# A change to a kernel

A Trainium2 kernel in raw Bass. Each change is traced through the code before it is run; then its result is given, and at the end why.

## The inputs

From the reference program:

~~~python
kernel_name = 'mk_xattn_ffn_d4_seqx_r8_612d60'
~~~

The reference program's inputs, by name, type and shape:

~~~text
x: float32 [8, 128, 128]
ctx_1024: float32 [8, 128, 128]
L0_xattn_wq_w: float32 [128, 128]
L0_xattn_wq_b: float32 [128]
L0_xattn_wk_w: float32 [128, 128]
L0_xattn_wk_b: float32 [128]
L0_xattn_wv_w: float32 [128, 128]
L0_xattn_wv_b: float32 [128]
L0_xattn_wo_w: float32 [128, 128]
L0_xattn_wo_b: float32 [128]
L0_ffn_Wg: float32 [128, 8]
L0_ffn_gamma: float32 [8, 128]
L0_ffn_beta: float32 [8, 128]
L0_ffn_W1: float32 [8, 128, 512]
L0_ffn_b1: float32 [8, 512]
L0_ffn_W2: float32 [8, 512, 128]
L0_ffn_b2: float32 [8, 128]
L1_xattn_Wk: float32 [128, 128]
L1_xattn_bk: float32 [128]
L1_xattn_Wv: float32 [128, 128]
L1_xattn_bv: float32 [128]
L1_xattn_Wq: float32 [16, 128, 128]
L1_xattn_bq: float32 [16, 128]
L1_xattn_Wo: float32 [2048, 128]
L1_xattn_bo: float32 [128]
L1_xattn_Wg: float32 [128, 512]
L1_xattn_bg: float32 [512]
L1_xattn_Wl: float32 [128, 512]
L1_xattn_bl: float32 [512]
L1_xattn_Wm: float32 [512, 128]
L1_xattn_bm: float32 [128]
L1_xattn_g1: float32 [128]
L1_xattn_b1: float32 [128]
L1_xattn_g2: float32 [128]
L1_xattn_b2: float32 [128]
L1_ffn_Wg: float32 [128, 16]
L1_ffn_bg: float32 [16]
L1_ffn_bias: float32 [16]
L1_ffn_W1: float32 [16, 128, 256]
L1_ffn_b1: float32 [16, 256]
L1_ffn_W2: float32 [16, 256, 128]
L1_ffn_b2: float32 [16, 128]
L2_xattn_Wq: float32 [128, 128]
L2_xattn_bq: float32 [128]
L2_xattn_Wk: float32 [128, 128]
L2_xattn_bk: float32 [128]
L2_xattn_Wv: float32 [128, 128]
L2_xattn_bv: float32 [128]
L2_xattn_Wo: float32 [128, 128]
L2_xattn_bo: float32 [128]
L2_ffn_router_w: float32 [8, 128]
L2_ffn_w_gate: float32 [8, 128, 512]
L2_ffn_w_up: float32 [8, 128, 512]
L2_ffn_w_down: float32 [8, 512, 128]
L3_xattn_w_sim: float32 [384]
L3_xattn_b_sim: float32 [1]
L3_xattn_W_qv: float32 [512, 128]
L3_xattn_b_qv: float32 [128]
L3_ffn_router_w: float32 [8, 128]
L3_ffn_router_b: float32 [8]
L3_ffn_w1: float32 [8, 128, 512]
L3_ffn_b1: float32 [8, 512]
L3_ffn_w2: float32 [8, 512, 128]
L3_ffn_b2: float32 [8, 128]
L3_ffn_gamma: float32 [128]
L3_ffn_beta: float32 [128]
~~~

## The kernel

This version passes the check below. Parts that the changes do not touch are left out, as marked.

~~~python
import concourse.bass as bass
from concourse import mybir
from contextlib import ExitStack
NB, P, D = 8, 128, 128
T = NB * P
H = 16
DH = D // H
E0, F0 = 8, 512
E1, F1 = 16, 256
E2, F2 = 8, 512
F3 = 512
FM = 512
# ... lines 13 to 15 left out
COLS, ROWS, SQS = {}, {}, {}
def _place(table, names):
    at = 0
# ... lines 19 to 31 left out
    for step in range(groups):
# ... lines 33 to 38 left out
    for stage, n, back in stages(order, groups, True, False):
# ... lines 40 to 46 left out
    for stage, n, back in stages(order, groups, False, True):
# ... lines 48 to 51 left out
        self.eng, self.sem, self.n = eng, sem, 0
    def one(self):
        self.n += 1
        return 1
# ... lines 56 to 60 left out
def build(nc, x_in, ctx_in, ctxT_in, cols_in, rows_in, sq_in, w0_in, w1q_in, w1o_in, w1m_in, w1_in,
# ... lines 62 to 69 left out
    with ctx:
        def sb(name, shape, dt=F32):
            return ctx.enter_context(nc.sbuf_tensor(name, shape, dt))
        def sem(name):
            return ctx.enter_context(nc.semaphore(name))
# ... lines 75 to 89 left out
        h_hi = sb("hidden_hi", [P, 8, 512], F32R)
        h_lo = sb("hidden_lo", [P, 8, 512], F32R)
        scratch = sb("scratch", [P, 10, 512])
        hT_all = sb("hidden", [P, 2, 4, 512])
# ... lines 94 to 111 left out
        w_in = sb("weights_in", [P, 1024])
        w_hi = sb("weights_in_hi", [P, 2, 1024], F32R)
# ... lines 114 to 117 left out
        cw_wide = scratch[:, 0:4, :].rearrange("p (s a) t -> p s (a t)", s=2)
        h_full = hT_all[:, :, :, :].rearrange("p a c t -> p (a c) t")
        h_hi32 = h_hi[:, :, :].bitcast(F32)
# ... lines 121 to 171 left out
        def col(name, i=0, n=1):
            at = COLS[name][0] + i
            return cols[:, bass.ds(at, n)] if not isinstance(at, int) else cols[:, at:at + n]
# ... lines 175 to 183 left out
        bank = [banks[i // 2][:, i % 2, :] for i in range(8)]
# ... lines 185 to 197 left out
        w_in_loaded = sem("w_in_loaded")
# ... lines 199 to 265 left out
        input_hi_ready = sem("input_hi_ready")
        w_in_ready = [sem("w_in_ready0"), sem("w_in_ready1")]
        w_in_free = [sem("w_in_free0"), sem("w_in_free1")]
        w_out_free = [sem("w_out_free0"), sem("w_out_free1")]
        y_done = sem("y_done")
        y_free = sem("y_free")
# ... lines 272 to 277 stand in the diff
        lo_ready_pool = sem("lo_ready_pool")
        outputs_done = sem("outputs_done")
        outputs_read = sem("outputs_read")
        w2_rounded = sem("w2_rounded")
        w2_split = sem("w2_split")
        cw_turned = sem("cw_turned")
        cw_rows_ready = sem("cw_rows_ready")
        cw_stored = sem("cw_stored")
        cw_wide_loaded = [sem("cw_wide_loaded0"), sem("cw_wide_loaded1")]
# ... lines 287 to 318 left out
        class FFN:
            def __init__(self, experts, width, gated, first, bias, up_bias):
                self.E, self.FC, self.gated = experts, width // P, gated
                self.first, self.bias, self.up_bias = first, bias, up_bias
            def w1(self, part, sub, fc):
                return part[:, sub, fc * P:(fc + 1) * P]
            def up(self, part, sub, fc):
                at = self.FC * P + fc * P
                return part[:, sub, at:at + P]
            def w2(self, sub, fc):
                return w_out[:, sub, fc * D:(fc + 1) * D]
            def in_columns(self):
                return (2 if self.gated else 1) * self.FC * P
            def columns(self):
                return self.in_columns() + self.FC * D
            def hidden_bank(self, n, k):
                return k % 3 if self.gated else (self.FC * n + k) % 4
# ... lines 336 to 338 left out
                return 6 + n % 2 if self.gated else 4 + n
        ffn0 = FFN(E0, F0, False, ACT.Relu, "b1_0", None)
        mlp1 = FFN(1, FM, True, ACT.Relu, "bg1", "bl1")
        class Experts(FFN):
            def __init__(self, experts, width, gated, first, bias, before, cw_rows):
                super().__init__(experts, width, gated, first, bias, None)
# ... lines 345 to 383 stand in the diff
                return self.at["read"] + step + 1
            def split_count(self, e):
                return self.at["w2"] + e - 1
            def wide_count(self, e):
                return 16 * (self.at["wide"] + e // 2)
        cw_rows1 = nc.dram_tensor("cw_rows1", [E1, T], F32).ap()
        cw_rows2 = nc.dram_tensor("cw_rows2", [E2, T], F32).ap()
        ffn1 = Experts(E1, F1, False, ACT.Relu, "b1_1", None, cw_rows1)
        ffn2 = Experts(E2, F2, True, ACT.Silu, None, ffn1, cw_rows2)
        ffn3 = FFN(1, F3, False, ACT.Relu, "b1_3", None)
        def halves(eng, order, f, close, between={}, before_last=None, after_first=None):
            groups, iterations = (2, 1) if f.E == 1 else (4, f.E // 2)
            last = order[-1][0]
            for stage, n, back in stages(order, groups, True, False):
# ... lines 398 to 403 left out
            if iterations > 1:
                with eng.Fori(1, iterations) as i:
                    for stage, n, back in stages(order, groups, True, True):
# ... lines 407 to 414 left out
        def _(sp):
            sp.dma_start(x[:, :, :], x_in).then_inc(x_loaded, 16)
            sp.dma_start(ctxT[:, :], ctxT_in).then_inc(ctx_loaded, 16)
            first = SQS["wk1"][0]
            sp.dma_start(sq[:, 0:first], sq_in[:, 0:first]).then_inc(sq_loaded, 16)
            sp.dma_start(cols[:, :], cols_in).then_inc(cols_loaded, 16)
            sp.dma_start(rows[:, :], rows_in.broadcast_to([P, ROWS["end"]])).then_inc(rows_loaded, 16)
            sp.dma_start(sq[:, first:SQS["end"]], sq_in[:, first:SQS["end"]]).then_inc(sq_rest_loaded, 16)
            sp.dma_start(b2_0[:, :], b2_0_in).then_inc(b2_loaded, 16)
            sp.dma_start(b2_1[:, :], b2_1_in).then_inc(b2_loaded, 16)
            sp.sem_inc(w_loaded_free, 1)
            for sub in range(2):
                sp.sem_inc(w_out_free[sub], 1)
            def load_weights(source, f, sub):
                cut, end = f.in_columns(), f.columns()
                sp.wait_ge(w_loaded_free, 1)
                sp.sem_inc(w_loaded_free, -1)
                sp.dma_start(w_in[:, 0:cut], source[:, 0:cut]).then_inc(w_in_loaded, 16)
                sp.wait_ge(w_out_free[sub], 1)
                sp.sem_inc(w_out_free[sub], -1)
                sp.dma_start(w_out[:, sub, 0:end - cut], source[:, cut:end]).then_inc(w_out_loaded[sub], 16)
            def load_experts(source, f):
                with sp.Fori(0, f.E // 2) as i:
                    for sub in range(2):
                        load_weights(source[bass.ds(2 * i + sub, 1), :, :]
                                     .rearrange("e p n -> p (e n)"), f, sub)
            def load_mixed(source, f):
                cut, end = f.in_columns(), f.columns()
                def load_first(e):
                    sp.wait_ge(w_loaded_free, 1)
                    sp.sem_inc(w_loaded_free, -1)
                    sp.dma_start(w_in[:, 0:cut], source[e, :, 0:cut]).then_inc(w_in_loaded, 16)
                def load_second(e):
                    if e < 2:
                        sp.wait_ge(w_out_free[e], 1)
                        sp.sem_inc(w_out_free[e], -1)
                    elif e < 4:
                        sp.wait_ge(outputs_done, f.outputs_count(2 * e - 3))
                    else:
                        sp.wait_ge(w2_split, f.split_count(e - 2))
                    sp.dma_start(w_out[:, e % 2, 0:end - cut], source[e, :, cut:end])\
# ... lines 456 to 462 stand in the diff
                    load_first(e)
                    load_second(e)
                load_first(2)
                load_first(3)
                load_second(2)
                sp.wait_ge(cw_rows_ready, f.at["turned"] + 2)
                sp.dma_start(f.cw_rows, cwT[0:f.E, :]).then_inc(cw_stored, 16)
                sp.wait_ge(cw_stored, 16)
                sp.sem_inc(cw_stored, -16)
# ... lines 472 to 474 left out
                for e in range(4, f.E):
# ... lines 476 to 479 left out
            sp.dma_start(wq1[:, :, :], w1q_in).then_inc(w1_attn_loaded, 16)
            sp.dma_start(wo1[:, :, :], w1o_in).then_inc(w1_attn_loaded, 16)
            load_weights(w1m_in, mlp1, 0)
            load_mixed(w1_in, ffn1)
            sp.dma_start(ctx_tok[:, :, :], ctx_in).then_inc(ctx_tok_loaded, 16)
            load_mixed(w2_in, ffn2)
            load_weights(w3_in, ffn3, 0)
            for half in range(2):
                sp.wait_ge(result_ready, 1)
                sp.sem_inc(result_ready, -1)
                four = slice(4 * half, 4 * half + 4)
                sp.dma_start(out[:, four, :], x[:, four, :]).then_inc(store_done, 16)
            sp.wait_ge(store_done, 32)
        @block.gpsimd
        def _(pool):
# ... lines 495 to 532 left out
            def narrow_attention(prune):
                pool.wait_ge(qkv_ready_pool, 1)
                pool.sem_inc(qkv_ready_pool, -1)
                def spread_queries_keys(it, n):
# ... lines 537 to 550 left out
                    pool.tensor_tensor(q_b_lo[:, at, :], qT[:, tok], q_b_hi[:, at, :],
                                       ALU.subtract).then_inc(st.sem, st.one())
# ... lines 553 to 598 left out
            def split_weights(f, sub):
                n = slice(0, f.in_columns())
                pool.wait_ge(w_in_loaded, 16)
                pool.sem_inc(w_in_loaded, -16)
                pool.wait_ge(w_in_free[sub], 1)
                pool.sem_inc(w_in_free[sub], -1)
                pool.tensor_scalar(w_hi[:, sub, n], w_in[:, n], 1.0, None, ALU.mult)\
                    .then_inc(st.sem, st.one())
                pool.wait_ge(st.sem, st.n)
                pool.tensor_tensor(w_lo[:, sub, n], w_in[:, n], w_hi[:, sub, n], ALU.subtract)\
                    .then_inc(st.sem, st.one())
                pool.wait_ge(st.sem, st.n)
                pool.sem_inc(w_in_ready[sub], 1)
                pool.sem_inc(w_loaded_free, 1)
                st.close()
# ... lines 614 to 625 stand in the diff
                    pool.sem_inc(w_in_ready[e % 2], 1)
                    pool.sem_inc(w_loaded_free, 1)
                def split_second(e):
                    n = slice(0, f.FC * D)
                    pool.wait_ge(w2_rounded, f.split_count(e))
                    pool.tensor_tensor(w2_lo[:, e % 2, n], w_out[:, e % 2, n], w2_hi[:, e % 2, n], ALU.subtract)\
                        .then_inc(w2_split, 1)
# ... lines 633 to 656 stand in the diff
                pool.sem_inc(rows_wanted, -1)
                pool.tensor_tensor(mv[:, :, :], xm[:, :, :], row_b("bm1"), ALU.add).then_inc(rows_added, 1)
                pool.tensor_tensor(x[:, :, :], x[:, :, :], row_b("be2"), ALU.add).then_inc(rows_added, 1)
            def split_other_experts(f):
                split_weights(f, 1)
                with pool.Fori(1, f.E // 2):
                    for sub in range(2):
                        split_weights(f, sub)
            def wide_attention():
                def self_products(it, n):
# ... lines 667 to 669 left out
                    pool.tensor_tensor(qmk[:, n % 2, :, :], qh[:, n % 2, :, :],
                                       qT[:, tok][:, None, :].broadcast_to([P, 4, P]), ALU.mult)\
                        .then_inc(qmk_ready, 1)
                def self_values(it, n):
                    pool.wait_ge(self_w_ready, 1)
                    pool.sem_inc(self_w_ready, -1)
                    pool.tensor_tensor(mva[:, n % 2, :, :],
                                       mv[:, bass.ds(2 * it + n // 4, 1), :].broadcast_to([P, 4, D]),
                                       self_w[:, n % 2, :, None].broadcast_to([P, 4, D]), ALU.mult)\
# ... lines 679 to 707 left out
        def _(act):
            st = Steps(act, act_steps)
            def evacuate_transposed(dst, also=(), split=False, at=0):
                for half in range(2):
                    act.wait_ge(transposed, 1)
                    act.sem_inc(transposed, -1)
                    tokens = slice(half * 512, (half + 1) * 512)
                    act.activation(dst[:, tokens], bank[at + half][:, :], ACT.Copy).then_inc(st.sem, st.one())
# ... lines 716 to 725 left out
            def enter_halves(f):
                def take(half):
                    act.wait_ge(transposed, 1)
                    act.sem_inc(transposed, -1)
                    tokens = slice(half * 512, (half + 1) * 512)
                    source = bank[f.output_bank(half)][:, :]
                    act.activation(in_hi[:, 0, tokens], source, ACT.Copy).then_inc(st.sem, st.one())
                    act.activation(xnT[:, tokens], source, ACT.Copy).then_inc(st.sem, st.one())
# ... lines 734 to 738 left out
            def narrow_attention(prune):
                def exps(it, n):
                    act.wait_ge(neg_max_ready, 1)
                    act.sem_inc(neg_max_ready, -1)
                    for i in range(8):
                        h = 8 * (n % 2) + i
                        act.activation(prob[:, n // 2 % 2, h, :], b8(n % 3)[:, i, :], ACT.Exp,
                                       bias=neg_max8[:, n % 4, i:i + 1],
# ... lines 747 to 765 left out
            def wide_attention():
# ... lines 767 to 771 left out
                def copy_headsT(it, n):
                    act.wait_ge(headsT_done, 1)
                    act.sem_inc(headsT_done, -1)
                    act.activation(headsT[:, n % 2, :, :], b4(5), ACT.Copy).then_inc(headsT_ready, 1)
# ... lines 776 to 794 left out
            def ffn(f, enter=True):
                tokens_in = enter_halves(f) if enter else None
                def hidden(i, n):
                    half, e = n % 2, 2 * i + n // 2
                    for fc in range(f.FC):
# ... lines 800 to 803 left out
                        kw = {"bias": col(f.bias, e * f.FC + fc)} if f.bias else {}
                        act.activation(hT[:, half, fc, :], bank[f.hidden_bank(n, fc)][:, :], f.first, **kw)\
# ... lines 806 to 808 left out
                order = [(hidden, range(4), 0)]
                halves(act, order, f, st.close, {2: router_exp} if f.E > 1 else {})
            def mixed(f):
                tokens_in = enter_halves(f)
                def first_layer(s, fc):
                    e, j = s // 2, f.slot(s, fc)
                    if s >= f.ring:
                        act.wait_ge(outputs_done, f.outputs_count(s - f.ring))
                    act.wait_ge(hidden_done, f.hidden_count(s, fc))
                    kw = {"bias": col(f.bias, e * f.FC + fc)} if f.bias else {}
                    act.activation(h_full[:, j, :], bank[f.hidden_bank(s, fc)][:, :], f.first, **kw)\
                        .then_inc(first_ready, 1)
# ... lines 821 to 829 stand in the diff
                    act.sem_inc(w_out_loaded[e % 2], -16)
                    if e >= 4:
                        act.wait_ge(outputs_done, f.outputs_count(2 * e - 3))
                    act.activation(w2_hi[:, e % 2, n], w_out[:, e % 2, n], ACT.Copy).then_inc(w2_rounded, 1)
                def copy_weights():
                    for half in range(2):
                        act.wait_ge(cw_turned, f.at["turned"] + half + 1)
                        act.activation(cwT[0:f.E, half * 512:(half + 1) * 512],
                                       bank[f.turned[half]][0:f.E, :], ACT.Copy).then_inc(cw_rows_ready, 1)
                for s in range(f.plain):
                    if s == 2:
                        router_exp()
                    for fc in range(f.FC):
# ... lines 843 to 866 stand in the diff
                    act.wait_ge(outputs_done, f.outputs_count(f.steps - 2 + half))
                    act.activation(y_feat[:, 4 * half:4 * half + 4, :], b4(f.sums[half]), ACT.Copy)\
                        .then_inc(sums_ready, 1)
            act.wait_ge(cols_loaded, 16)
            evacuate_transposed(xnT)
# ... lines 872 to 883 left out
            for g in range(2):
                act.wait_ge(x3_neg, 1)
                act.sem_inc(x3_neg, -1)
                for i in range(4):
                    b = 4 * g + i
                    act.activation(prob[:, 0, b, :], b4(g)[:, i, :], ACT.Exp,
                                   bias=neg_max[:, g, i:i + 1], accum_out=z[:, 0, b:b + 1])\
# ... lines 891 to 901 left out
        def _(pe):
# ... lines 903 to 922 left out
            def split_products(o, left, right, start, stop):
                mm(o, left(LOW), right(HIGH), start=start, stop=False)
                mm(o, left(HIGH), right(LOW), start=False, stop=False)
                return mm(o, left(HIGH), right(HIGH), start=False, stop=stop)
# ... lines 927 to 1103 left out
            def ffn(f, b2=None, source=None, router=None):
                def hidden(i, n):
                    first = isinstance(i, int) and i == 0
# ... lines 1107 to 1119 left out
                    tokens = slice(half * 512, (half + 1) * 512)
                    for fc in range(f.FC):
# ... lines 1122 to 1127 left out
                        at_bank = f.hidden_bank(n, fc)
# ... lines 1129 to 1137 left out
                def output(i, n):
# ... lines 1139 to 1146 left out
                    for t in range(4):
                        tokens = slice(t * P, (t + 1) * P)
# ... lines 1149 to 1155 left out
                def routing():
# ... lines 1157 to 1159 left out
                    if router is not None:
                        route(router, f.E, xnT)
                halves(pe, [(hidden, range(4), 0), (output, range(4), 1)], f, lambda: None, {0: routing},
                       (lambda: bias_products(b2, f.E)) if b2 else None,
                       (lambda: turn_weights(f.E)) if b2 else None)
                pe.wait_ge(y_free, y_banks)
                pe.sem_inc(y_free, -y_banks)
            def mixed(f, b2, source, router):
                def hidden(s):
                    sub, half = s // 2 % 2, s % 2
                    if s == 0:
                        transpose_half(0, source, f.output_bank(0))
                    if s == 1 and f.FC == 2:
                        transpose_half(1, source, f.output_bank(1))
                    if half == 0:
                        pe.wait_ge(w_in_ready[sub], 1)
                        pe.sem_inc(w_in_ready[sub], -1)
                    if s < 2:
                        pe.wait_ge(input_ready, 1)
                        pe.sem_inc(input_ready, -1)
                    tokens = slice(half * 512, (half + 1) * 512)
# ... lines 1181 to 1200 stand in the diff
                        m.then_inc(hidden_done, 1)
                def routing():
                    pe.wait_ge(feat_ready, 2)
                    pe.sem_inc(feat_ready, -2)
                    route(router, f.E, xnT, f.logits)
                def turn_weights():
# ... lines 1207 to 1210 left out
                    for half in range(2):
                        if f.gated and half == 1:
                            pe.wait_ge(outputs_read, f.read_count(0))
                        for i in range(4):
                            t = pe.transpose(b4(f.turned[half])[0:f.E, i, :], cw[:, 4 * half + i, 0:f.E],
                                             ident[:, :])
                        t.then_inc(cw_turned, 1)
                def plain_output(s):
# ... lines 1219 to 1222 left out
                    if f.gated:
                        pe.wait_ge(gated_ready, f.gated_count(s, f.FC - 1))
                        if s in (1, 2):
                            pe.wait_ge(cw_rows_ready, f.at["turned"] + s)
                        if s == 3:
                            pe.wait_ge(outputs_read, f.read_count(1))
                    else:
                        pe.wait_ge(first_ready, f.first_count(s, f.FC - 1))
                        if s >= 2:
                            pe.wait_ge(outputs_read, f.read_count(s - 2))
                    for t in range(4):
                        for fc in range(f.FC):
                            m = mm(b4(f.plain_banks[s])[:, t, :], h_full[:, f.slot(s, fc), t * P:(t + 1) * P],
                                   f.w2(sub, fc), start=(fc == 0), stop=(fc == f.FC - 1))
                    m.then_inc(outputs_done, 1)
                def output(s):
                    e, half = s // 2, s % 2
                    o, opening, last = bank[f.sums[half]][:, :], s < f.plain + 2, s >= f.steps - 2
                    if half == 0:
                        pe.wait_ge(w2_split, f.split_count(e))
                    if opening:
                        pe.wait_ge(cw_rows_ready, f.at["turned"] + 2)
                        if f.gated:
                            pe.wait_ge(outputs_read, f.read_count(2 + half))
                    if opening and b2:
# ... lines 1248 to 1266 stand in the diff
                for s in range(f.steps + f.lag):
                    if s < f.steps:
                        hidden(s)
                    if s == 1:
                        routing()
                    if s == 2 and f.gated:
                        turn_weights()
                    if f.lag <= s < f.lag + f.plain:
                        plain_output(s - f.lag)
                    elif s >= f.lag + f.plain:
                        output(s - f.lag)
                    if s == f.plain - 1 and not f.gated:
                        turn_weights()
                for half in range(2):
                    pe.wait_ge(sums_ready, f.at["sums"] + half + 1)
# ... lines 1282 to 1383 left out
        def _(dve):
# ... lines 1385 to 1399 left out
            def norm_apply(half, src, dst, give=None, gamma=None, shift=None, meanwhile=None):
# ... lines 1401 to 1411 left out
                for b in batches:
                    if gamma:
                        dve.scalar_tensor_tensor(dst[:, b, :], src[:, b, :], rstd[:, b:b + 1], shift(b),
                                                 ALU.mult, ALU.add).then_inc(st.sem, st.one())
                    else:
                        dve.tensor_scalar(dst[:, b, :], src[:, b, :], mean_var[:, b, 0:1], rstd[:, b:b + 1],
                                          ALU.subtract, ALU.mult).then_inc(st.sem, st.one())
# ... lines 1419 to 1431 left out
            def add_row_to_x(name):
                dve.tensor_tensor(x[:, :, :], x[:, :, :], row_b(name), ALU.add).then_inc(st.sem, st.one())
# ... lines 1434 to 1436 left out
            def copy_projected(dst, at, bias, scale):
                for half in range(2):
                    dve.wait_ge(projected, 1)
                    dve.sem_inc(projected, -1)
                    dve.tensor_scalar(dst[:, half * 512:(half + 1) * 512], bank[at + half][:, :],
                                      col(bias), scale, ALU.add, ALU.mult).then_inc(st.sem, st.one())
# ... lines 1443 to 1455 left out
            def narrow_attention(prune):
# ... lines 1457 to 1481 left out
                def scale_out(it, n):
# ... lines 1483 to 1488 left out
                    dve.tensor_tensor(attT[:, n // 2 * P:n // 2 * P + P], out_copy[:, at, :],
                                      bank[7][:, 256:256 + P], ALU.mult).then_inc(st.sem, st.one())
# ... lines 1491 to 1509 left out
                def rank(it, n):
                    dve.wait_ge(ranked_done, 1)
                    dve.sem_inc(ranked_done, -1)
                    dve.tensor_scalar(ranked[:, 0:P], bank[7][0:2 * H, P - 1::-1][:, 0:P], -1.0, None,
                                      ALU.mult).then_inc(st.sem, st.one())
# ... lines 1515 to 1533 left out
                def keep_values(it, n):
# ... lines 1535 to 1538 left out
                    dve.tensor_tensor(v_kept[:, :, :, :].rearrange("p b h c -> p (b h) c"),
                                      v_wide[:, :, :, :].rearrange("p b h c -> p (b h) c"),
                                      bank[7][:, 0:2 * H][:, :, None].broadcast_to([P, 2 * H, 32]),
                                      ALU.mult).then_inc(st.sem, st.one())
# ... lines 1543 to 1558 left out
            def attention_output():
                dve.wait_ge(x_bias_ready, 1)
                dve.sem_inc(x_bias_ready, -1)
                for half in range(2):
# ... lines 1563 to 1565 left out
                    dve.tensor_tensor(part, part, b4(2 + half), ALU.add).then_inc(st.sem, st.one())
# ... lines 1567 to 1569 left out
            def wide_attention():
# ... lines 1571 to 1581 left out
                def maxima(it, n):
# ... lines 1583 to 1590 left out
                    dve.tensor_scalar(neg_max[:, n, :], m, -SC1, None, ALU.mult).then_inc(st.sem, st.one())
                    dve.wait_ge(st.sem, st.n)
                    dve.scalar_tensor_tensor(self_arg[:, n % 2, :], own, SC1, neg_max[:, n, :],
                                             ALU.mult, ALU.add).then_inc(st.sem, st.one())
# ... lines 1595 to 1636 left out
            def route(experts, biases, give=(), at=7):
# ... lines 1638 to 1649 left out
                for b in range(NB):
                    dve.max(best[:, b, :], logits[:, b, 0:experts]).then_inc(st.sem, st.one())
# ... lines 1652 to 1663 left out
                dve.tensor_scalar(w_a[:, :], gap_exp[:, :], 1.0, None, ALU.add).then_inc(st.sem, st.one())
# ... lines 1665 to 1667 left out
                dve.tensor_tensor(w_b[:, :], w_a[:, :], gap_exp[:, :], ALU.mult).then_inc(st.sem, st.one())
                full = [P, NB, experts]
# ... lines 1670 to 1685 left out
            def copy_weights(experts):
                dve.wait_ge(cwT_done, 1)
                dve.sem_inc(cwT_done, -1)
                for half in range(2):
                    dve.tensor_copy(cwT[0:experts, half * 512:(half + 1) * 512],
                                    bank[4 + half][0:experts, :]).then_inc(st.sem, st.one())
# ... lines 1692 to 1694 left out
            def add_biases():
                dve.wait_ge(bias_done, 1)
                dve.sem_inc(bias_done, -1)
                for half in range(2):
                    part = x[:, 4 * half:4 * half + 4, :]
                    dve.tensor_tensor(part, part, b4(4 + half), ALU.add).then_inc(st.sem, st.one())
                dve.wait_ge(st.sem, st.n)
                dve.sem_inc(y_free, 2)
            def split_input(half):
                tokens = slice(half * 512, (half + 1) * 512)
                dve.wait_ge(input_hi_ready, 1)
                dve.sem_inc(input_hi_ready, -1)
                dve.tensor_tensor(in_lo[:, 0, tokens], xnT[:, tokens], in_hi[:, 0, tokens],
                                  ALU.subtract).then_inc(input_ready, 1)
            def scaled_input(e, sub):
                for half in range(2):
                    tokens = slice(half * 512, (half + 1) * 512)
                    for part in (in_hi, normed):
                        dve.tensor_scalar(part[:, sub, tokens], kT[:, tokens], col("gamma0", e),
                                          col("beta0", e), ALU.mult, ALU.add).then_inc(st.sem, st.one())
                    dve.wait_ge(st.sem, st.n)
                    dve.tensor_tensor(in_lo[:, sub, tokens], normed[:, sub, tokens],
                                      in_hi[:, sub, tokens], ALU.subtract).then_inc(input_ready, 1)
            def ffn(f, finish, between={}, before_last=None):
                def gate(i, n):
                    half = n % 2
                    for fc in range(f.FC):
# ... lines 1722 to 1725 left out
                        h, up = hT[:, half, fc, :], bank[3 + f.hidden_bank(n, fc)][:, :]
# ... lines 1727 to 1729 left out
                        else:
                            dve.tensor_tensor(h, up, h, ALU.mult).then_inc(h_ready, 1)
# ... lines 1732 to 1741 left out
                order = [(output, range(4), 1)]
                if f is ffn0:
                    order.insert(0, (next_input, (0, 2), 0))
                if f.gated:
                    order.insert(0, (gate, range(4), 0))
                st.close()
                halves(dve, order, f, st.close, between, before_last)
            def combine(e, n, ps):
                for t in range(4):
                    b = 4 * (n % 2) + t
                    dve.scalar_tensor_tensor(x[:, b, :], ps[:, t, :], cw[:, b, bass.ds(e, 1)],
# ... lines 1753 to 1787 stand in the diff
                    dve.wait_ge(st.sem, st.n)
# ... lines 1789 to 1809 stand in the diff
                        plain_output(s - f.lag)
            def add_sums(half):
                f_half = slice(4 * half, 4 * half + 4)
                dve.wait_ge(sums_turned, 1)
                dve.sem_inc(sums_turned, -1)
                dve.tensor_tensor(x[:, f_half, :], x[:, f_half, :], b4(half), ALU.add)\
                    .then_inc(st.sem, st.one())
                dve.wait_ge(st.sem, st.n)
            def residual_into(dst):
                def finish(e, n, ps):
                    part = dst[:, 4 * n:4 * n + 4, :]
                    dve.tensor_tensor(part, part, ps, ALU.add).then_inc(st.sem, st.one())
# ... lines 1822 to 1847 left out
            def weights0():
                route(E0, [], give=[cw_ready])
                dve.tensor_tensor(cw_sum[:, :], w_a[:, :], w_b[:, :], ALU.add).then_inc(st.sem, st.one())
                dve.wait_ge(st.sem, st.n)
                for b in range(NB):
                    dve.scalar_tensor_tensor(x[:, b, :], xn[:, b, :], cw_sum[:, b:b + 1], x[:, b, :],
                                             ALU.mult, ALU.add).then_inc(st.sem, st.one())
# ... lines 1855 to 1870 left out
            dve.tensor_tensor(xn[:, :, :], xn[:, :, :], row_b("bo1"), ALU.add).then_inc(st.sem, st.one())
# ... lines 1872 to 1908 left out
            def add_features(banks):
                dve.wait_ge(st.sem, st.n)
                for half in range(2):
# ... lines 1912 to 1914 left out
                    dve.tensor_tensor(part, part, b4(banks + half), ALU.add).then_inc(st.sem, st.one())
# ... lines 1916 to 1988 left out
            dve.tensor_tensor(normed[:, 0, :], xnT[:, :], kT[:, :], ALU.mult).then_inc(st.sem, st.one())
# ... lines 1990 to 2001 left out
            dve.tensor_tensor(mv[:, :, :], xn[:, :, :], row_b("b2_3"), ALU.add).then_inc(st.sem, st.one())
# ... lines 2003 to 2060 left out
~~~

## The check

Each version is built for the chip and then run in the instruction-level simulator with its race detector on. The run must end, and the outputs must be finite and agree with the reference within bounds. A version can fail by a data race, a semaphore race, a deadlock, NaN or inf, wrong values, a read of memory that it has not written, or a refusal by the build. The simulator fills memory that was never written with NaN and refuses most reads of bytes that still belong to an earlier tile.

## Change 1, to the kernel above

~~~diff
--- before.py
+++ after.py
@@ -272,6 +272,9 @@
         hidden_done = sem("hidden_done")
         first_ready = sem("first_ready")
         gated_ready = sem("gated_ready")
+        scaled_ready = sem("scaled_ready")
+        full_ready = sem("full_ready")
+        w1_rounded = sem("w1_rounded")
         weighted_ready = sem("weighted_ready")
         hi_ready = sem("hi_ready")
         lo_ready = sem("lo_ready")
@@ -345,39 +348,46 @@
                 self.cw_rows = cw_rows
                 self.steps, self.plain = 2 * experts, 4
                 self.lag, self.ring = (1, 2) if gated else (2, 4)
-                self.slots = 3 if gated else 4
                 self.logits, self.turned, self.sums = (6, (6, 7), (7, 6)) if gated else (4, (7, 4), (7, 4))
                 self.plain_banks = (7, 6, 7, 6) if gated else (5, 6, 5, 6)
                 new = self.steps - self.plain
-                self.totals = {"hidden": self.steps * self.FC,
-                               "first": self.steps * self.FC if gated else self.plain * self.FC + new,
-                               "gated": self.steps * self.FC if gated else 0, "weighted": new * self.FC,
-                               "hi": new * self.FC, "lo": new, "lo_pool": 3 * new if gated else new,
-                               "outputs": self.steps, "read": self.plain, "w2": experts - 2, "turned": 2,
-                               "sums": 2, "wide": experts // 2 - 1}
+                self.totals = {"hidden": self.steps * self.FC * (2 if gated else 1),
+                               "first": (self.steps if gated else self.plain) * self.FC,
+                               "gated": self.plain * self.FC if gated else 0,
+                               "scaled": new * self.FC if gated else 0, "weighted": new * self.FC,
+                               "hi": new * self.FC, "full": 0 if gated else new,
+                               "lo": new * (4 if gated else 1), "lo_pool": 0 if gated else new,
+                               "outputs": self.steps, "read": self.plain, "w1": experts - 2,
+                               "w2": experts - 2, "turned": 2, "sums": 2, "wide": experts // 2 - 1}
                 self.at = {k: before.at[k] + before.totals[k] if before else 0 for k in self.totals}
             def hidden_bank(self, step, fc):
-                return (step * self.FC + fc) % self.slots
+                k = step * self.FC + fc
+                return k % 2 if self.gated else k % 4
+            def up_bank(self, step, fc):
+                return 2 + fc
             def slot(self, step, fc):
                 return step % self.ring * self.FC + fc
-            def hidden_count(self, step, fc):
-                return self.at["hidden"] + step * self.FC + fc + 1
+            def hidden_count(self, step, fc, up=False):
+                k = step * self.FC + fc
+                return self.at["hidden"] + (2 * k + (2 if up else 1) if self.gated else k + 1)
             def first_count(self, step, fc):
-                if self.gated or step < self.plain:
-                    return self.at["first"] + step * self.FC + fc + 1
-                return self.at["first"] + self.plain * self.FC + step - self.plain + 1
+                return self.at["first"] + step * self.FC + fc + 1
             def gated_count(self, step, fc):
                 return self.at["gated"] + step * self.FC + fc + 1
+            def scaled_count(self, step, fc):
+                return self.at["scaled"] + (step - self.plain) * self.FC + fc + 1
             def weighted_count(self, step, fc):
-                back = fc if self.gated else 1 - fc
-                return self.at["weighted"] + (step - self.plain) * self.FC + back + 1
+                return self.at["weighted"] + (step - self.plain) * self.FC + fc + 1
             def hi_count(self, step, fc):
-                return self.weighted_count(step, fc) - self.at["weighted"] + self.at["hi"]
-            def lo_count(self, step):
-                return self.at["lo"] + step - self.plain + 1
-            def lo_pool_count(self, step, fc):
-                per = 3 if self.gated else 1
-                return self.at["lo_pool"] + per * (step - self.plain) + fc + 1
+                return self.at["hi"] + (step - self.plain) * self.FC + fc + 1
+            def full_count(self, step):
+                return self.at["full"] + step - self.plain + 1
+            def lo_count(self, step, fc):
+                return self.at["lo"] + ((step - self.plain) * 4 + fc + 1 if self.gated else step - self.plain + 1)
+            def lo_pool_count(self, step):
+                return self.at["lo_pool"] + step - self.plain + 1
+            def round_count(self, e):
+                return self.at["w1"] + e - 1
             def outputs_count(self, step):
                 return self.at["outputs"] + step + 1
             def read_count(self, step):
@@ -456,7 +466,10 @@
                         .then_inc(w_out_loaded[e % 2], 16)
                 def load_wide(e):
                     if e >= 4:
-                        sp.wait_ge(weighted_ready, f.weighted_count(2 * e - 3, f.FC - 1 if f.gated else 0))
+                        if f.gated:
+                            sp.wait_ge(scaled_ready, f.scaled_count(2 * e - 3, f.FC - 1))
+                        else:
+                            sp.wait_ge(weighted_ready, f.weighted_count(2 * e - 3, f.FC - 1))
                     sp.dma_start(cw_wide[:, e % 2, :], f.cw_rows[e:e + 1, :].broadcast_to([P, T]))\
                         .then_inc(cw_wide_loaded[e % 2], 16)
                 for e in range(2):
@@ -614,12 +627,7 @@
             def mixed(f):
                 def split_first(e):
                     n = slice(0, f.in_columns())
-                    pool.wait_ge(w_in_loaded, 16)
-                    pool.sem_inc(w_in_loaded, -16)
-                    pool.wait_ge(hidden_done, f.hidden_count(2 * e - 3, f.FC - 1))
-                    pool.tensor_scalar(w_hi[:, e % 2, n], w_in[:, n], 1.0, None, ALU.mult)\
-                        .then_inc(st.sem, st.one())
-                    pool.wait_ge(st.sem, st.n)
+                    pool.wait_ge(w1_rounded, f.round_count(e))
                     pool.tensor_tensor(w_lo[:, e % 2, n], w_in[:, n], w_hi[:, e % 2, n], ALU.subtract)\
                         .then_inc(st.sem, st.one())
                     pool.wait_ge(st.sem, st.n)
@@ -633,24 +641,33 @@
                     if e >= f.E - 2:
                         pool.wait_ge(w2_split, f.split_count(e))
                         pool.sem_inc(w_out_free[e % 2], 1)
-                def low_part(s, fc):
-                    j = f.slot(s, fc)
-                    pool.wait_ge(hi_ready, f.hi_count(s, fc))
+                def low_part(s):
+                    j = f.slot(s, 0)
+                    pool.wait_ge(hi_ready, f.hi_count(s, 0))
+                    pool.wait_ge(full_ready, f.full_count(s))
                     pool.tensor_tensor(h_lo[:, j, :], h_full[:, j, :], h_hi32[:, j, :], ALU.subtract)\
                         .then_inc(lo_ready_pool, 1)
+                def scale(s, fc):
+                    e, half, h = s // 2, s % 2, h_full[:, f.slot(s, fc), :]
+                    pool.wait_ge(cw_wide_loaded[e % 2], f.wide_count(e))
+                    pool.wait_ge(first_ready, f.first_count(s, fc))
+                    pool.tensor_tensor(h, h, cw_wide[:, e % 2, half * 512:(half + 1) * 512], ALU.mult)\
+                        .then_inc(scaled_ready, 1)
                 split_weights(f, 1)
                 split_first(2)
                 split_first(3)
                 split_second(2)
-                first_at, second_at = (1, 0) if f.gated else (0, 1)
                 for s in range(f.plain, f.steps):
                     e = s // 2
-                    for fc in range(3 if f.gated else 1):
-                        low_part(s, fc)
-                    if s % 2 == first_at and e + 2 < f.E:
+                    if f.gated:
+                        for fc in range(4):
+                            scale(s, fc)
+                    else:
+                        low_part(s)
+                    if s % 2 == 0 and e >= 3:
+                        split_second(e)
+                    if s % 2 == 1 and e + 2 < f.E:
                         split_first(e + 2)
-                    if s % 2 == second_at and e + 1 < f.E:
-                        split_second(e + 1)
                 st.close()
             def mlp_rows():
                 pool.wait_ge(rows_wanted, 1)
@@ -821,9 +838,21 @@
                 def high_part(s, fc):
                     j = f.slot(s, fc)
                     act.wait_ge(weighted_ready, f.weighted_count(s, fc))
-                    relu = not f.gated and fc == 1
-                    act.activation(h_hi[:, j, :], h_full[:, j, :], ACT.Relu if relu else ACT.Copy)\
-                        .then_inc(hi_ready, 1)
+                    if f.gated:
+                        act.activation(h_hi[:, j, :], bank[f.up_bank(s, fc)][:, :], ACT.Copy).then_inc(hi_ready, 1)
+                    elif fc == 1:
+                        act.activation(h_hi[:, j, :], bank[f.hidden_bank(s, fc)][:, :], ACT.Relu)\
+                            .then_inc(hi_ready, 1)
+                    else:
+                        act.activation(h_hi[:, j, :], h_full[:, j, :], ACT.Relu).then_inc(hi_ready, 1)
+                        act.wait_ge(hi_ready, f.hi_count(s, fc))
+                        act.activation(h_full[:, j, :], h_full[:, j, :], ACT.Relu).then_inc(full_ready, 1)
+                def round_first(e):
+                    n = slice(0, f.in_columns())
+                    act.wait_ge(w_in_loaded, 16)
+                    act.sem_inc(w_in_loaded, -16)
+                    act.wait_ge(hidden_done, f.hidden_count(2 * e - 3, f.FC - 1, True))
+                    act.activation(w_hi[:, e % 2, n], w_in[:, n], ACT.Copy).then_inc(w1_rounded, 1)
                 def round_second(e):
                     n = slice(0, f.FC * D)
                     act.wait_ge(w_out_loaded[e % 2], 16)
@@ -843,24 +872,31 @@
                         if (s, fc) == f.second_half_at():
                             tokens_in(1)
                         first_layer(s, fc)
+                    if s in (1, 2):
+                        round_first(s + 1)
                     if s == f.plain - 1 - (1 if f.gated else 0):
                         copy_weights()
                 round_second(2)
                 for s in range(f.plain, f.steps):
-                    first_layer(s, 0)
                     if f.gated:
+                        first_layer(s, 0)
+                        first_layer(s, 1)
+                        high_part(s, 0)
+                        first_layer(s, 2)
+                        high_part(s, 1)
+                        first_layer(s, 3)
+                        high_part(s, 2)
+                        high_part(s, 3)
+                    else:
                         if s > f.plain:
-                            high_part(s - 1, 3)
-                        for fc in range(1, 4):
-                            first_layer(s, fc)
-                            high_part(s, fc - 1)
-                    else:
-                        high_part(s, 1)
+                            high_part(s - 1, 1)
                         high_part(s, 0)
-                    if s % 2 == (0 if f.gated else 1) and s // 2 + 1 < f.E:
-                        round_second(s // 2 + 1)
-                if f.gated:
-                    high_part(f.steps - 1, 3)
+                    if s % 2 == 0 and s // 2 >= 3:
+                        round_second(s // 2)
+                    if s % 2 == 1 and s // 2 + 2 < f.E:
+                        round_first(s // 2 + 2)
+                if not f.gated:
+                    high_part(f.steps - 1, 1)
                 for sub in range(2):
                     act.sem_inc(w_in_free[sub], 1)
                 for half in range(2):
@@ -1181,20 +1217,25 @@
                     for fc in range(f.FC):
                         if s == 0 and f.FC == 4 and fc == 2:
                             transpose_half(1, source, f.output_bank(1))
-                        if s * f.FC + fc >= f.slots:
-                            s_was, fc_was = divmod(s * f.FC + fc - f.slots, f.FC)
-                            if f.gated:
-                                pe.wait_ge(gated_ready, f.gated_count(s_was, fc_was))
-                            elif s_was < f.plain or fc_was == 0:
-                                pe.wait_ge(first_ready, f.first_count(s_was, fc_was))
+                        if f.gated and s * f.FC + fc >= 2:
+                            pe.wait_ge(first_ready, f.first_count(*divmod(s * f.FC + fc - 2, f.FC)))
+                        elif not f.gated and s >= 2:
+                            if s - 2 < f.plain:
+                                pe.wait_ge(first_ready, f.first_count(s - 2, fc))
+                            elif fc == 0:
+                                pe.wait_ge(weighted_ready, f.weighted_count(s - 2, fc))
                             else:
-                                pe.wait_ge(weighted_ready, f.weighted_count(s_was, fc_was))
-                        at_bank = f.hidden_bank(s, fc)
-                        m = split_products(bank[at_bank][:, :],
+                                pe.wait_ge(lo_ready, f.lo_count(s - 2, fc))
+                        m = split_products(bank[f.hidden_bank(s, fc)][:, :],
                                            lambda part: f.w1((w_lo, w_hi)[part], sub, fc),
                                            lambda part: (in_lo, in_hi)[part][:, 0, tokens], True, True)
                         if f.gated:
-                            m = split_products(bank[3 + at_bank][:, :],
+                            m.then_inc(hidden_done, 1)
+                            if 0 < s <= f.plain:
+                                pe.wait_ge(gated_ready, f.gated_count(s - 1, fc))
+                            elif s > f.plain:
+                                pe.wait_ge(lo_ready, f.lo_count(s - 1, fc))
+                            m = split_products(bank[f.up_bank(s, fc)][:, :],
                                                lambda part: f.up((w_lo, w_hi)[part], sub, fc),
                                                lambda part: (in_lo, in_hi)[part][:, 0, tokens],
                                                True, True)
@@ -1248,19 +1289,19 @@
                         pe.wait_ge(b2_loaded, 32)
                         mm(o, b2[0:f.E, :], cwT[0:f.E, half * 512:(half + 1) * 512], start=True, stop=False)
                         opening = False
-                    order = range(4) if f.gated else (1, 0)
-                    for fc in order:
+                    for fc in range(f.FC):
                         w2 = slice(fc * D, (fc + 1) * D)
                         pe.wait_ge(hi_ready, f.hi_count(s, fc))
                         mm(o, w2_lo[:, e % 2, w2], h_hi[:, f.slot(s, fc), :], start=opening, stop=False)
                         opening = False
                         mm(o, w2_hi[:, e % 2, w2], h_hi[:, f.slot(s, fc), :], start=False, stop=False)
+                    order = range(4) if f.gated else (1, 0)
                     for fc in order:
                         w2 = slice(fc * D, (fc + 1) * D)
-                        if fc == f.FC - 1:
-                            pe.wait_ge(lo_ready, f.lo_count(s))
+                        if f.gated or fc == 1:
+                            pe.wait_ge(lo_ready, f.lo_count(s, fc))
                         else:
-                            pe.wait_ge(lo_ready_pool, f.lo_pool_count(s, fc))
+                            pe.wait_ge(lo_ready_pool, f.lo_pool_count(s))
                         m = mm(o, w2_hi[:, e % 2, w2], h_lo[:, f.slot(s, fc), :], start=False,
                                stop=(last and fc == order[-1]))
                     m.then_inc(outputs_done, 1)
@@ -1753,35 +1794,34 @@
                                              x[:, b, :], ALU.mult, ALU.add).then_inc(st.sem, st.one())
             def mixed(f, biases):
                 def gate(s, fc):
+                    dve.wait_ge(hidden_done, f.hidden_count(s, fc, True))
                     dve.wait_ge(first_ready, f.first_count(s, fc))
                     h = h_full[:, f.slot(s, fc), :]
-                    dve.tensor_tensor(h, bank[3 + f.hidden_bank(s, fc)][:, :], h, ALU.mult)\
-                        .then_inc(gated_ready, 1)
+                    dve.tensor_tensor(h, bank[f.up_bank(s, fc)][:, :], h, ALU.mult).then_inc(gated_ready, 1)
                 def weigh(s, fc):
-                    e, half = s // 2, s % 2
-                    h, tokens = h_full[:, f.slot(s, fc), :], slice(half * 512, (half + 1) * 512)
-                    cw_e = cw_wide[:, e % 2, tokens]
-                    dve.wait_ge(cw_wide_loaded[e % 2], f.wide_count(e))
+                    e, half, h = s // 2, s % 2, h_full[:, f.slot(s, fc), :]
                     if f.gated:
-                        dve.wait_ge(gated_ready, f.gated_count(s, fc))
-                        dve.tensor_tensor(h, h, cw_e, ALU.mult).then_inc(weighted_ready, 1)
-                    elif fc == 0:
-                        dve.wait_ge(first_ready, f.first_count(s, fc))
-                        dve.tensor_tensor(h, h, cw_e, ALU.mult).then_inc(weighted_ready, 1)
+                        up = bank[f.up_bank(s, fc)][:, :]
+                        dve.wait_ge(hidden_done, f.hidden_count(s, fc, True))
+                        dve.wait_ge(scaled_ready, f.scaled_count(s, fc))
+                        dve.tensor_tensor(up, up, h, ALU.mult).then_inc(weighted_ready, 1)
                     else:
+                        source = bank[f.hidden_bank(s, fc)][:, :]
+                        dve.wait_ge(cw_wide_loaded[e % 2], f.wide_count(e))
                         dve.wait_ge(outputs_done, f.outputs_count(s - f.ring))
                         dve.wait_ge(hidden_done, f.hidden_count(s, fc))
-                        dve.scalar_tensor_tensor(h, bank[f.hidden_bank(s, fc)][:, :], col(f.bias, e * f.FC + fc),
-                                                 cw_e, ALU.add, ALU.mult).then_inc(weighted_ready, 1)
+                        dve.scalar_tensor_tensor(h if fc == 0 else source, source, col(f.bias, e * f.FC + fc),
+                                                 cw_wide[:, e % 2, half * 512:(half + 1) * 512],
+                                                 ALU.add, ALU.mult).then_inc(weighted_ready, 1)
                 def low_part(s, fc):
                     j = f.slot(s, fc)
                     dve.wait_ge(hi_ready, f.hi_count(s, fc))
                     if f.gated:
-                        dve.tensor_tensor(h_lo[:, j, :], h_full[:, j, :], h_hi32[:, j, :], ALU.subtract)\
-                            .then_inc(lo_ready, 1)
+                        dve.tensor_tensor(h_lo[:, j, :], bank[f.up_bank(s, fc)][:, :], h_hi32[:, j, :],
+                                          ALU.subtract).then_inc(lo_ready, 1)
                     else:
-                        dve.scalar_tensor_tensor(h_lo[:, j, :], h_full[:, j, :], 0.0, h_hi32[:, j, :],
-                                                 ALU.max, ALU.subtract).then_inc(lo_ready, 1)
+                        dve.scalar_tensor_tensor(h_lo[:, j, :], bank[f.hidden_bank(s, fc)][:, :], 0.0,
+                                                 h_hi32[:, j, :], ALU.max, ALU.subtract).then_inc(lo_ready, 1)
                 def plain_output(s):
                     dve.wait_ge(outputs_done, f.outputs_count(s))
                     combine(s // 2, s, b4(f.plain_banks[s]))
@@ -1789,21 +1829,27 @@
                     dve.sem_inc(outputs_read, 1)
                 st.close()
                 for s in range(f.steps + 1):
-                    if f.gated and s < f.steps:
+                    if f.gated and s < f.plain:
                         for fc in range(4):
                             if (s, fc) == (0, 2):
                                 split_input(1)
                             gate(s, fc)
-                            if s > f.plain and fc == 0:
-                                low_part(s - 1, 3)
-                            if s >= f.plain:
-                                weigh(s, fc)
-                    elif f.gated:
-                        low_part(s - 1, 3)
+                    elif f.gated and s < f.steps:
+                        weigh(s, 0)
+                        weigh(s, 1)
+                        low_part(s, 0)
+                        weigh(s, 2)
+                        low_part(s, 1)
+                        weigh(s, 3)
+                        low_part(s, 2)
+                        low_part(s, 3)
                     elif f.plain <= s < f.steps:
+                        weigh(s, 0)
+                        if s > f.plain:
+                            low_part(s - 1, 1)
                         weigh(s, 1)
-                        weigh(s, 0)
-                        low_part(s, 1)
+                    elif s == f.steps and not f.gated:
+                        low_part(s - 1, 1)
                     if s == (1 if f.gated else 2):
                         route(f.E, biases, [cw_ready], f.logits)
                     if f.lag <= s < f.lag + f.plain:
~~~

### Trace

1. The diff, in order.
- Semaphores `scaled_ready`, `full_ready`, `w1_rounded` are added.
- `Experts`: `slots` goes; totals and count functions are rewritten; gated hidden bank is k%2 (banks 0, 1), up bank 2+fc (2..5); non-gated stays k%4.
- SP `load_wide`: gated waits on `scaled_ready`, else on `weighted_ready` at fc=FC-1.
- Pool: `split_first` loses its rounding; `low_part` handles slot fc 0 only; `scale` multiplies `h_full` by `cw_wide`; the loop is reordered.
- ACT: `high_part` reads PSUM; `round_first` is new; the loop is reordered.
- PE: bank-reuse waits, two `hidden_done` increments per gated fc, order of the final products.
- DVE: `weigh` writes PSUM, `low_part` reads PSUM, the loop is reordered.

2. Counts for ffn1 (E=16, FC=2, steps 32, plain 4, lag 2, ring 4, new 28). `hidden` 64: one increment per (s,fc). `first` 8: ACT `first_layer` runs only for s<4 now. `weighted` 56, DVE order fc 0 then 1. `hi` 56. `full` 28. `lo` 28, `lo_pool` 28. `w1` 14, from e=2..15, `round_count(2)`=1. All agree with one increment each.
For ffn2 (E=8, FC=4, steps 16, new 12): `hidden` 128, `first` 64, `gated` 16, `scaled` 48, `weighted` 48, `hi` 48, `lo` 48, `lo_pool` 0, `w1` 6. The printed increments match.

3. Does `hi` order match the counts in ffn1? ACT at s=4 issues `high_part(4,0)`; at s=5 `high_part(4,1)`, then `high_part(5,0)`; after the loop `high_part(31,1)`. So hi increments go (4,0),(4,1),(5,0)...; `hi_count` = 2(s-4)+fc+1. Agreed. DVE weigh order: (4,0),(4,1),(5,0),(5,1). Agreed.

4. Non-gated deadlock search. DVE at s=5: `weigh(5,0)`, `low_part(4,1)`, `weigh(5,1)`. `weigh(5,0)` waits `outputs_done(1)` and `hidden_done(5,0)`. PE at s=5 `hidden(5)` waits: s-2=3<4, `first_ready(3,fc)`. Then PE runs `plain_output(3)`, and at s=6 `hidden(6)`: fc 0 waits `weighted(4,0)`, fc 1 waits `lo(4,1)`. `low_part(4,1)` needs `hi(4,1)`, which ACT issues at s=5 after `weighted(4,1)`. None needs `hidden(6)`. PE then `output(4)`.
A middle step s=10: `hidden(10)` needs `lo(8,1)`, issued by DVE at its s=9 after `weigh(9,0)`, which needs `hidden(9,0)` and `outputs_done(5)`. `output(5)` follows `hidden(7)` on PE; it precedes. Closed.
At the tail, DVE s=32 issues `low_part(31,1)`, PE s=32, 33 run outputs 30, 31. `output(31)` needs hi(31,1), from ACT after its loop. Fine.

5. Banks in ffn1: bank = (2s+fc)%4, so step s and s-2 share banks. `weigh(s,1)` writes back in place to bank 2·(s%2)+1; ACT reads it after `weighted`; DVE reads it after `hi`; PE overwrites after `lo`. Each engine pair is ordered. Is bank (s,0) free after `weighted(s,0)`? Its only reader is that weigh. Yes. But f.logits is 4, turned (7,4), plain banks 5, 6, sums 7, 4: outside 0..3.
`plain_output` of DVE for s=4, 5: combines banks 5, 6, untouched.

6. Does `h_full` slot reuse hold in ffn1? `weigh(s,0)` writes slot s%4·2 after `outputs_done(s-4)`. `output(s-4)` waits `lo_pool(s-4)`, so Pool's read of `h_full` and `h_hi` ended. ACT's in-place Relu ended before `full_ready`, which Pool awaited. `h_hi` slot written by `high_part`: `weighted(s,·)` implies `outputs_done(s-4)` through DVE: for fc 1 also. `h_lo` write by Pool waits `hi`; transitive. In-place Relu waits on `hi_ready`, ordering the two ACT instructions. For s=4..7 the earlier plain slots were read by `plain_output(s-4)`, counted by `outputs_done`. Closed.
`h_hi` holds relu(w), `h_full` relu(w), difference correct; cw is zero or a positive softmax weight, so relu(cw·(u+b)) = cw·relu(u+b). DVE `low_part` computes max(source,0)-h_hi. Correct for fc 1, since `source` holds (u+b)·cw.

7. W1 rounding. `round_first(2)` on ACT comes after the s=1 first layers; it waits `w_in_loaded` 16, then `hidden_done(1, last)`. For non-gated the `up` argument is ignored. Who else consumes `w_in_loaded`? Pool `split_weights(f,1)` for e=1, and a split for e=0 in a part left out. Here lies a question: the semaphore is now waited on by two engines. Load of e=2 waits `w_loaded_free`, incremented by Pool after e=1's split, and Pool decrements `w_in_loaded` before that. So ACT could see `w_in_loaded`≥16 while that belongs to e=1 unless ACT is held behind: ACT's wait at `round_first(2)` occurs after its `first_layer(1, FC-1)`, which waits `hidden_done(1,last)`. That is step 1, expert 0. PE step 1 does not need e=1 weights at all.
So on the ACT queue: `first_layer(1,1)` done, then `act.wait_ge(w_in_loaded, 16)` may come while e=1's load is complete and Pool has not yet decremented. Pool's `split_weights(f,1)` waits `w_in_loaded` and decrements at once, before `w_in_free[1]`.

8. Can Pool be that late? Pool does e=0's split first, which supplies `w_in_ready[0]`. It sets `w_in_ready[0]`, then `w_loaded_free`, letting SP load e=1. Pool then sits at its wait for e=1. ACT reaches its wait after PE has done steps 0 and 1, with no order against Pool's consumption of e=1. Timing: if e=1's DMA lands after ACT arrives, both ACT and Pool wait with the value at 0; then 16 arrives and both pass, both decrement, reaching -16. Otherwise Pool is early.

9. Is there an order that closes it? In ffn1, does any ACT wait before `round_first(2)` depend on Pool having decremented e=1? The printed ones: `enter_halves` waits `transposed`, `first_layer` waits `hidden_done(0..1)`. PE `hidden(0)`, `hidden(1)` wait `w_in_ready[0]`, `input_ready`; `w_in_ready[1]` is first awaited at s=2. `router_exp` stands before s=2's first layers, so after s=1: `if s == 2: router_exp()` precedes, but `round_first` sits at the end of the loop body, so the s=1 trip gives `round_first(2)`, before `router_exp`. The s=2 trip gives `round_first(3)`. 
10. So that stealing is open on the printed lines in ffn1, although in the ordinary timing Pool has consumed e=1's 16 long before PE ends step 1. It is a possible fault, dependent on the schedule and on how the detector treats two consumers.

11. Same call in ffn2. In the s=2 trip ACT runs `first_layer(2,0..3)`, then `round_first(3)`: `act.wait_ge(hidden_done, f.hidden_count(2 * e - 3, f.FC - 1, True))` with e=3, so step 3, fc 3, up. k = 15, count = at+32. PE in `hidden(3)`: k=12 waits `first_ready` of k=10, (2,2); k=13 waits (2,3); k=14 waits `first_count(*divmod(12, 4))` = (3,0). `first_layer(3,0)` is on ACT's queue in the s=3 trip, behind the `round_first(3)` wait. PE therefore cannot pass k=14, with `hidden_done` at most at+28, below at+32. ACT waits for PE, PE waits for ACT.

12. Does anything break that cycle? `first_ready` is incremented in `mixed` only by ACT's `first_layer`; `hidden_done` only by PE. `hidden_count(3,3,True)` = at + 2·15 + 2, and the bank wait `s * f.FC + fc >= 2` applies to every gated k from 2 up. Only two hidden banks exist, so k=14 cannot proceed. In ffn1 the same call is harmless: `hidden(3)` waits `first_ready(1,fc)` only. `round_first(2)` in ffn2 waits step 1, whose first layers ACT has already issued. In the main loop s=5 gives e=4 and step 5, after `first_layer(5,3)`. Only e=3 in ffn2 is placed one step too early.

13. Remaining places, ffn2. `weigh` reads one PSUM operand and one SBUF operand and writes fp32 to PSUM: legal for DVE. `scale` on Pool touches SBUF only. `load_wide(e)` waits `scaled(2e-3,3)`, the last reader of that `cw_wide` slot. `high_part` reads the up bank after `weighted`, `low_part` after `hi`, PE rewrites after `lo`: ordered across engines. `h_full` slot writes by `first_layer` await `outputs_done(s-2)`, and `output(s-2)` awaited the `lo` that follows the weigh read.

14. Weighing. The cycle of step 11 closes on every schedule once ACT reaches `round_first(3)` in ffn2: ACT holds for `hidden_done` at+32, which PE cannot raise without `first_ready` (3,0). The shared `w_in_loaded` of steps 7 to 10 comes earlier in time but is only possible, since Pool normally consumes its 16 first. The forecast is a deadlock, with a semaphore race as the next candidate.

Verdict before the run: it deadlocks (chance of passing: 4 in 100).

### Result

The version failed with a semaphore race.

~~~text
SemaphoreRace: Activation (I-2137) waits for semaphore $109 w_in_loaded >= 16 but is not ordered after Pool (I-750) (decremented it to 0), which can make it false again after SP (I-118) (incremented it to 16) met it: on hardware the wait may pass before that, after it, or never.
~~~

## Trying a fix

Step 7 found this race, left possible in step 10. On `$109 w_in_loaded`, Pool's decrement (I-750) matches expert 1's; Activation's wait (I-2137) matches `round_first(2)`, run before anything ties ACT to expert 1. Placing each rounding after step e's first layers orders both consumers and also removes step 11's cycle.

~~~diff
--- before.py
+++ after.py
@@ -873,6 +873,6 @@
                             tokens_in(1)
                         first_layer(s, fc)
-                    if s in (1, 2):
-                        round_first(s + 1)
+                    if s in (2, 3):
+                        round_first(s)
                     if s == f.plain - 1 - (1 if f.gated else 0):
                         copy_weights()
~~~

`first_layer(2, 0)` waits for PE's step 2, PE waited for `w_in_ready[1]`, and Pool raises that after its decrement, so ACT's wait is ordered. In ffn2 `round_first(3)` now follows `first_layer(3, 3)`, so PE can reach the counted increment. `router_exp` and ffn2's `copy_weights` keep producers that do not need the later rounding. The risk is a second fault in the rewritten main loops, at left-out buffer boundaries or in PSUM reuse; passing is more likely than not. Chance of passing: 73 in 100.

The patched version passed the check.

The pass confirms that the patched order meets the check and hits no deadlock; it does not prove step 11's cycle, which the patch also removed, and the version was not run on a chip. The body of `router_exp` is left out, so what the forecast says of it rests on lines that are not printed. The patch cures the race. It gives up rounding expert 2 ahead of step 2's first layers, and in `ffn1` it also delays `round_first(3)`, where neither fault needs it. No other place to mend shows.

## Why change 1 failed

The deciding rule comes from the message: a wait and another engine's decrement that can make it false must be ordered, and for expert 2's wait the decrement for expert 1 must come first. Before the change only Pool consumed `w_in_loaded`, so its queue order kept each load's wait behind the previous decrement.

On a schedule where ACT comes first, the 16 of expert 1's load can meet ACT's wait. A run on a chip could go wrong (not run): the Trainium skill's big-picture page says engines run in parallel and synchronize only through semaphores. ACT could round expert 1's `w_in` into `w_hi` slot 0, or leave Pool waiting.

The trace in hindsight. Steps 7 to 9 reached the exact pair. Steps 10 and 14 went wrong: step 10 called it "a possible fault, dependent on the schedule", and step 14 "only possible, since Pool normally consumes its 16 first". Both rest on an assumed speed. The check asks for an order, and step 9 had already found none on the printed lines. The race lies in `ffn1`, before the code that the forecast chose.

Step 8's fall to -16 is one interleaving; ACT's decrement may also come first and leave Pool waiting. Its "Otherwise Pool is early" is false, since no wait makes Pool early. Step 12's "Only e=3 in ffn2 is placed one step too early" holds for the deadlock alone: for the race, `round_first(2)` is a step too early as well.

The second fault, steps 11 and 12, recounts correctly: PE cannot pass k=14 in `ffn2`, so `hidden_done` is at most at+28 while ACT wants at+32. No run shows that deadlock. The patched version does not have it, because `round_first(3)` now follows `first_layer(3, 3)`.

To carry over. When a change lets a second engine wait on and decrement a shared semaphore, find the chain of waits that puts each of its waits after the other engine's preceding decrement. If there is none and that decrement can make the wait false, treat it as a definite semaphore race, however early the other engine usually runs.
